# A change to a kernel

A Trainium2 kernel in raw Bass. Each change is traced through the code before it is run; then its result is given, and at the end why.

## The inputs

From the reference program:

~~~python
kernel_name = 'mk_xattn_ffn_d1_seqx_r8_f67cd1'
~~~

The reference program's inputs, by name, type and shape:

~~~text
x: float32 [16, 128, 256]
ctx_2048: float32 [16, 128, 256]
L0_xattn_ln_w: float32 [256]
L0_xattn_ln_b: float32 [256]
L0_xattn_wq: float32 [2048, 256]
L0_xattn_wq_scale: float32 []
L0_xattn_q_in_scale: float32 [256]
L0_xattn_wqx: float32 [2048, 256]
L0_xattn_wqx_scale: float32 []
L0_xattn_qx_in_scale: float32 [256]
L0_xattn_wk: float32 [1024, 256]
L0_xattn_wk_scale: float32 []
L0_xattn_k_in_scale: float32 [256]
L0_xattn_wv: float32 [1024, 256]
L0_xattn_wv_scale: float32 []
L0_xattn_v_in_scale: float32 [256]
L0_xattn_w_kv_x: float32 [2048, 256]
L0_xattn_qln_w: float32 [128]
L0_xattn_qln_b: float32 [128]
L0_xattn_kln_w: float32 [128]
L0_xattn_kln_b: float32 [128]
L0_xattn_qxln_w: float32 [128]
L0_xattn_qxln_b: float32 [128]
L0_xattn_kxln_w: float32 [128]
L0_xattn_kxln_b: float32 [128]
L0_xattn_wproj: float32 [256, 4096]
L0_xattn_proj_w_scale: float32 []
L0_xattn_proj_in_scale: float32 []
L0_xattn_proj_smooth: float32 [4096]
L0_ffn_gate_w: float32 [8, 256]
L0_ffn_w1: float32 [8, 512, 256]
L0_ffn_w2: float32 [8, 256, 512]
L0_ffn_w3: float32 [8, 512, 256]
~~~

## The kernel

This version passes the check below. Parts that the changes do not touch are left out, as marked.

~~~python
import numpy as np
import concourse.bass as bass
from concourse import mybir
from collections import namedtuple
from contextlib import ExitStack
B, S, H = 16, 128, 256
D, NH, G = 128, 16, 8
E_, F_ = 8, 512
P = 128
KC = H // P
UH = 4
UG = UH * G // NH
HALF = NH // UH
NU = 2 * HALF
QW, KW = UH * D, UG * D
NL = UH + UG
LW = NL * D
CORE, CROSS = 0, 1
R_SUM, R_T, R_LOGIT, R_TOP, R_PLACE, R_SEND0, R_SEND1 = 6, 7, 0, 1, 3, 3, 5
U_XQX, U_XT = 2, 3
L_NORM, L_QKT, L_SCORE, L_PT, L_HEAD, L_OUT = 1, 2, 3, 4, 5, 6
FC = F_ // P
T_ALL = B * S
K_TOP = 2
REG = T_ALL + P
NT = K_TOP * T_ALL // P + E_ - 1
SPARE = E_ - 1
RW = H + 2
EPS = 1e-5
FP8_MAX = 448.0
FP8_TINY = 2.0 ** -6
SCORE = float(1.0 / np.sqrt(D))
WS = 16.0
C_LNW, C_LNB, C_IN, C_SMOOTH = 0, KC, 2 * KC, 2 * KC + 4 * KC
C_LN = C_SMOOTH + 2 * NH
C_S = C_LN + 8
C_E = C_S + 6
C_BASE = C_E + E_
C_TILE = C_BASE + E_
C_P = C_TILE + NT
C_DEST = C_P + 1
NCST = C_DEST + B * K_TOP
V_Q, V_K, V_V, V_QX = range(4)
def attention(nc: bass.Bass, m, x, ctxT, wunit, wpunit, wup, wdown, gateT, tri, pads, cst, eye):
# ... lines 45 to 47 left out
    ALU, ACT, AX = mybir.AluOpType, mybir.ActivationFunctionType, mybir.AxisListType
    with ExitStack() as es:
        def sb(name, shape, dt=fp32):
            return es.enter_context(nc.sbuf_tensor(name, shape, dt))
        def ps(name, shape, dt=fp32):
            return es.enter_context(nc.psum_tensor(name, shape, dt))
        def sem(name):
            return es.enter_context(nc.semaphore(name))
# ... lines 56 to 81 left out
        raw = work[:, 0:2 * LW].rearrange("p (a n) -> p a n", a=2)
        qn = work[:, 2 * LW:].rearrange("p (a n) -> p a n", a=2)
# ... lines 84 to 87 left out
        sfac = sb("sfac", [P, NL])
        vv = sb("vv", [P, NU, KW])
        qkT = sb("qkT", [P, 2, LW])
        smax = sb("smax", [P, 2, UH])
        nmax = sb("nmax", [P, 2, UH])
        esum = sb("esum", [P, 2, UH])
        rinv = sb("rinv", [P, 2, UH])
        pp = sb("pp", [P, 2, UH, P])
        pT = sb("pT", [P, 2, UH, P])
        y32 = sb("y32", [P, 2, UH, P])
        yb = sb("yb", [P, UH * P], bf16)
        ym = sb("ym", [P, UH * P], bf16)
        ya = sb("ya", [P, UH * P], bf16)
        catq = sb("catq", [P, 2, UH * P], bf16)
# ... lines 102 to 132 left out
        ps_s = ps("ps_s", [P, 512])
# ... lines 134 to 146 left out
        def need(eng, sm, b, k):
            if isinstance(b, int):
                if NU * b + k > 0:
                    eng.wait_ge(sm, min(NU * b + k, NU * B))
            else:
                eng.wait_ge(sm, b * NU + k)
        def need_b(eng, sm, b, k=0, per=1):
            if isinstance(b, int):
                if per * (b + k) > 0:
                    eng.wait_ge(sm, per * (b + k))
            else:
                eng.wait_ge(sm, b * per + per * k)
        def live(b, k):
            return not isinstance(b, int) or 0 <= NU * b + k < B * NU
        def has(b):
            return not isinstance(b, int) or 0 <= b < B
        def batches(eng, slot):
            for b in range(2):
                for u in range(NU):
                    slot(b, u)
            with eng.Fori(2, B - 1) as b:
                for u in range(NU):
                    slot(b, u)
            for n in range(NU * (B - 1), NU * (B + 1) + R_SEND1 + 1):
                slot(n // NU, n % NU)
# ... lines 172 to 190 left out
            def expert_up(e):
                sp.dma_start(w_raw[:, e % 2, :, :].rearrange("p c n -> p (c n)"), wup[e]).then_inc((s.xw_in0, s.xw_in1)[e % 2], 16)
            def expert_down(e):
                sp.dma_start(wp_raw[:, e % 2, :, :].rearrange("p c n -> p (c n)"), wdown[e]).then_inc((s.xp_in0, s.xp_in1)[e % 2], 16)
# ... lines 195 to 215 left out
            def input_transposed(bx):
                need_b(pe, s.xc_ok, bx, 1)
                for c in range(KC):
                    last = nc.tensor.transpose(ps_kT[:, KW + c * P:KW + (c + 1) * P], xc[:, c * P:(c + 1) * P], ident[:, :])
                last.then_inc(s.xT_ok, 1)
# ... lines 221 to 261 left out
                    def project(dst, version, lo, w):
                        for c in range(KC):
                            for half, wt in enumerate((w_hi, w_lo)):
                                last = nc.tensor.matmul(dst, xq[:, version, c, :], wt[:, u, c, lo:lo + w],
                                                        start=(c == 0 and half == 0), stop=(c == KC - 1 and half == 1))
                        return last
# ... lines 268 to 328 left out
        def _(act):
            def col(i):
                return c_sb[:, i:i + 1]
            def input_evacuated(bx):
                need_b(act, s.xT_ok, bx, 1)
                need_b(act, s.xq_cross, bx, 0)
                for c in range(KC):
                    last = nc.scalar.activation(tT[:, c, :], ps_kT[:, KW + c * P:KW + (c + 1) * P], ACT.Identity,
                                                bias=col(C_LNB + c), scale=col(C_LNW + c))
                last.then_inc(s.tT_ok, 1)
            def high_parts(u):
                act.wait_ge(s.wcentred, u + 1)
                nc.scalar.activation(wp_hi[:, u, :, :], wp_raw[:, u % 2, :, :], ACT.Copy)
                nc.scalar.activation(w_hi[:, u, :, :], w_raw[:, u % 2, :, :], ACT.Copy).then_inc(s.w_hi_ok, 1)
            def expert_high_parts(n):
                e = n - NU * (B - 1) - 1
                if 0 <= e < E_:
                    act.wait_ge((s.xw_in0, s.xw_in1)[e % 2], 16 * (e // 2 + 1))
                    act.wait_ge(s.proj, NU * (B - 1) + e + 1)
                    nc.scalar.activation(w_hi[:, e, :, :], w_raw[:, e % 2, :, :], ACT.Copy, scale=WS).then_inc(s.xw_hi, 1)
                e -= L_OUT
                if 0 <= e < E_:
                    act.wait_ge((s.xp_in0, s.xp_in1)[e % 2], 16 * (e // 2 + 1))
                    act.wait_ge(s.attn, NU * (B - 1) + e + 1)
                    nc.scalar.activation(wp_hi[:, e, :, :], wp_raw[:, e % 2, :, :], ACT.Copy, scale=WS).then_inc(s.xp_hi, 1)
# ... lines 354 to 372 left out
            def slot(b, u):
                if isinstance(b, int) and b == 0 and u + 1 < NU:
                    high_parts(u + 1)
                if isinstance(b, int):
                    expert_high_parts(NU * b + u)
                if u == 1 and live(b, 0):
                    need_b(act, s.ctx_in, b, 1, 16)
                    need(act, s.proj, b, 0)
                    nc.scalar.activation(ctx_hi[:, :, :], ctx_raw[:, :, :], ACT.Copy).then_inc(s.ctx_hi_ok, 1)
                k = u - L_SCORE
                if live(b, k):
                    need(act, s.negmax, b, k + 1)
                    need(act, s.pT_ps, b, k - 1)
                    for j in range(UH):
                        last = nc.scalar.activation(pp[:, k % 2, j, :], ps_s[:, j * P:(j + 1) * P], ACT.Exp,
                                                    bias=nmax[:, k % 2, j:j + 1], scale=SCORE,
                                                    accum_out=esum[:, k % 2, j:j + 1])
                    last.then_inc(s.exped, 1)
                if live(b, u):
                    need(act, s.proj, b, u + 1)
                    need(act, s.normed, b, u - 1)
                    need(act, s.squared, b, u - 1)
                    need(act, s.heads, b, u - NU + 1)
                    nc.scalar.activation(raw[:, u % 2, 0:QW], ps_q[:, :], ACT.Copy)
                    nc.scalar.activation(raw[:, u % 2, QW:LW], ps_kv[:, 0:KW], ACT.Copy)
                    nc.scalar.activation(vv[:, u, :], ps_kv[:, KW:2 * KW], ACT.Copy).then_inc(s.copied, 1)
                k = u - L_PT
                if live(b, k):
                    need(act, s.pT_ps, b, k + 1)
                    need(act, s.heads, b, k - 1)
                    nc.scalar.activation(pT[:, k % 2, :, :], ps_pT[:, :], ACT.Copy).then_inc(s.pT_ok, 1)
                k = u - L_QKT
                if live(b, k):
                    o = C_LN + 4 * (1 if k % NU >= HALF else 0)
                    need(act, s.qkT_ps, b, k + 1)
                    need(act, s.scores, b, k - 1)
                    nc.scalar.activation(qkT[:, k % 2, 0:QW], ps_qT[:, :], ACT.Identity, bias=col(o + 1), scale=col(o))
                    nc.scalar.activation(qkT[:, k % 2, QW:LW], ps_kT[:, 0:KW], ACT.Identity, bias=col(o + 3),
                                         scale=col(o + 2)).then_inc(s.qkT_ok, 1)
                    if u == U_XT and has(b + 1):
                        input_evacuated(b + 1)
                routing(b, u)
                k = u - L_HEAD
                if live(b, k):
                    need(act, s.heads, b, k + 1)
                    need(act, s.clipped, b, k - 1)
                    for j in range(UH):
                        h = (k % NU) * UH + j
                        last = nc.scalar.activation(y32[:, k % 2, j, :], ps_o[:, j * P:(j + 1) * P], ACT.Copy,
                                                    scale=rsm[:, h:h + 1])
                    last.then_inc(s.y_ok, 1)
            act.wait_ge(s.c_in, 32)
            act.wait_ge(s.rsm_ok, 2)
# ... lines 426 to 429 left out
        def _(dve):
            def scaled(dst, src, col_, **kw):
                return nc.vector.tensor_scalar(dst, src, col_, None, ALU.mult, **kw)
            def col(i):
                return c_sb[:, i:i + 1]
            def weights(u):
# ... lines 436 to 449 left out
                if u >= 2:
                    dve.wait_ge(s.wcentred, u - 1)
                nc.vector.tensor_scalar(w_mean[:, i, :], w_sum[:, i, :], 1.0 / D, None, ALU.mult).then_inc(s.wmeaned, 1)
            def low_parts(u):
                dve.wait_ge(s.w_hi_ok, u + 1)
                nc.vector.tensor_tensor(w_lo[:, u, :, :], w_raw[:, u % 2, :, :], w_hi[:, u, :, :], ALU.subtract).then_inc(s.w_lo_ok, 1)
            def expert_low_parts(n):
                e = n - NU * (B - 1) - 1
                if 0 <= e < E_:
                    dve.wait_ge(s.xw_hi, e + 1)
                    nc.vector.scalar_tensor_tensor(out=w_lo[:, e, :, :], in0=w_raw[:, e % 2, :, :], scalar=WS, in1=w_hi[:, e, :, :],
                                                   op0=ALU.mult, op1=ALU.subtract).then_inc(s.xw_lo, 1)
                e -= L_OUT
                if 0 <= e < E_:
                    dve.wait_ge(s.xp_hi, e + 1)
                    nc.vector.scalar_tensor_tensor(out=wp_lo[:, e, :, :], in0=wp_raw[:, e % 2, :, :], scalar=WS, in1=wp_hi[:, e, :, :],
                                                   op0=ALU.mult, op1=ALU.subtract).then_inc(s.xp_lo, 1)
            def statistics(b):
                need_b(dve, s.h_ok, b, 0)
                nc.vector.memset(mark[:, :], 0.0)
                nc.vector.bn_stats(hst[:, :], h_all[:, b - 1, :]).then_inc(s.h_st, 1)
                need_b(dve, s.h_st, b, 0)
                nc.vector.memset(mark[:, :], 0.0)
                nc.vector.bn_aggr(hmv[:, :], hst[:, :]).then_inc(s.h_mv, 1)
                need_b(dve, s.h_mv, b, 0)
                nc.vector.tensor_scalar(hr[:, 0:1], hmv[:, 1:2], EPS, None, ALU.add).then_inc(s.h_var, 1)
            def choice(b):
                need_b(dve, s.lg_ok, b, -1)
                nc.vector.memset(mark[:, :], 0.0)
                nc.vector.max(top[:, :], lg[:, :]).then_inc(s.top_ok, 1)
                need_b(dve, s.top_ok, b, -1)
                need_b(dve, s.ed_ok, b, -2)
                nc.vector.tensor_tensor(dl[:, :], top[:, 1:2], top[:, 0:1], ALU.subtract).then_inc(s.dl_ok, 1)
                nc.vector.max_index(topi[:, :], top[:, :], lg[:, :]).then_inc(s.topi_ok, 1)
                need_b(dve, s.topi_ok, b, -1)
# ... lines 485 to 487 left out
                nc.vector.tensor_tensor(chosen[:, :, :], topf[:, 0:K_TOP].unsqueeze(2).to_broadcast(shape),
                                        c_sb[:, C_E:C_E + E_].unsqueeze(1).to_broadcast(shape), ALU.is_equal).then_inc(s.chosen_ok, 1)
                need_b(dve, s.chosen_ok, b, -1)
                nc.vector.tensor_tensor(member[:, :], chosen[:, 0, :], chosen[:, 1, :], ALU.add).then_inc(s.member_ok, 1)
            def placing(b):
                need_b(dve, s.rank_ok, b, -1)
                nc.vector.tensor_tensor(place[:, :], rank[:, 0, :], cntb[:, :], ALU.add).then_inc(s.place_ok, 1)
                need_b(dve, s.ed_ok, b, -1)
                nc.vector.tensor_scalar(den[:, :], ed[:, :], 1.0, WS, ALU.add, ALU.mult).then_inc(s.den_ok, 1)
                need_b(dve, s.place_ok, b, -1)
                nc.vector.tensor_tensor(cntb[:, :], cntb[:, :], rank[:, 1, :], ALU.add).then_inc(s.count_ok, 1)
                need_b(dve, s.den_ok, b, -1)
                nc.vector.reciprocal(pr[:, 0:1], den[:, :]).then_inc(s.p0_ok, 1)
                shape = [P, K_TOP, E_]
                nc.vector.tensor_tensor(placed[:, :, :], chosen[:, :, :], place[:, :].unsqueeze(1).to_broadcast(shape),
                                        ALU.mult).then_inc(s.placed_ok, 1)
                need_b(dve, s.p0_ok, b, -1)
                nc.vector.tensor_tensor(pr[:, 1:2], pr[:, 0:1], ed[:, :], ALU.mult).then_inc(s.p1_ok, 1)
                need_b(dve, s.placed_ok, b, -1)
                nc.vector.tensor_reduce(posf[:, :], placed[:, :, :], AX.X, ALU.add).then_inc(s.posf_ok, 1)
                need_b(dve, s.p1_ok, b, -1)
                need_b(dve, s.tail1, b, -2)
                nc.vector.tensor_copy(tail[:, :, 0], pr[:, :])
                dest = c_sb[:, C_DEST:C_DEST + B * K_TOP].rearrange("p (b k) -> p b k", k=K_TOP)
                nc.vector.tensor_copy(tail[:, :, 1], dest[:, b - 2, :]).then_inc(s.tail_ok, 1)
                need_b(dve, s.posf_ok, b, -1)
                need_b(dve, s.sent1, b, -2, 16)
                nc.vector.tensor_copy(posi[:, :], posf[:, :]).then_inc(s.pos_ok, 1)
            def input_normalised(bx):
                dve.wait_ge(s.x0_in if isinstance(bx, int) and bx == 0 else s.x_in, 16)
                row = h_all[:, bx, :]
                nc.vector.bn_stats(xst[:, :], row).then_inc(s.xstat, 1)
# ... lines 520 to 522 left out
                need_b(dve, s.xmean, bx, 1)
                nc.vector.tensor_scalar(xr[:, 0:1], xmv[:, 1:2], 1.0 + EPS, EPS * EPS, ALU.mult, ALU.add).then_inc(s.xvar, 1)
                need_b(dve, s.xfac, bx, 1)
                need_b(dve, s.xT_ok, bx, 0)
                nc.vector.tensor_scalar(xc[:, :], row, xmv[:, 0:1], xr[:, 1:2], ALU.subtract, ALU.mult).then_inc(s.xc_ok, 1)
            def input_quantised(bx, versions, done):
                n = len(versions) * KC
# ... lines 530 to 533 left out
                nc.vector.tensor_tensor(xy[:, 0:n, :].rearrange("p (v c) s -> p v c s", c=KC),
                                        tT[:, :, :].unsqueeze(1).to_broadcast([P, nv, KC, P]),
                                        scales.unsqueeze(3).to_broadcast([P, nv, KC, P]), ALU.mult).then_inc(s.xdiv, 1)
                def step(sm):
                    if isinstance(bx, int):
                        dve.wait_ge(sm, 2 * bx + odd + 1)
                    else:
                        dve.wait_ge(sm, bx * 2 + (odd + 1))
                step(s.xdiv)
                nc.vector.tensor_scalar(xyb[:, 0:n, :], xy[:, 0:n, :], FP8_MAX, -FP8_MAX, ALU.min, ALU.max).then_inc(s.xclip, 1)
                step(s.xclip)
                nc.vector.tensor_scalar(xm[:, 0:n, :].bitcast(u16), xyb[:, 0:n, :].bitcast(u16), 0x7F80, None,
                                        ALU.bitwise_and).then_inc(s.xmask, 1)
                step(s.xmask)
                nc.vector.tensor_scalar(xm[:, 0:n, :], xm[:, 0:n, :], FP8_TINY, 24.0, ALU.max, ALU.mult).then_inc(s.xmagic, 1)
                step(s.xmagic)
                nc.vector.tensor_tensor(xs[:, 0:n, :], xyb[:, 0:n, :], xm[:, 0:n, :], ALU.add).then_inc(s.xadd, 1)
                step(s.xadd)
                if done is s.xq_core:
# ... lines 553 to 557 left out
                dst = dst.rearrange("p v c s -> p (v c) s")
                nc.vector.tensor_tensor(dst, xs[:, 0:n, :], xm[:, 0:n, :], ALU.subtract).then_inc(done, 1)
            def slot(b, u):
                if isinstance(b, int) and b == 0:
                    if u + 1 < NU:
                        low_parts(u + 1)
                    if u + 2 < NU:
                        weights(u + 2)
                if isinstance(b, int):
                    expert_low_parts(NU * b + u)
                if u == R_TOP and has(b - 2):
                    choice(b)
                if u == R_T and has(b - 1):
                    need_b(dve, s.h_fac, b, 0)
                    need_b(dve, s.sent1, b, -1, 16)
                    need_b(dve, s.x2T_ps, b, -1)
                    nc.vector.tensor_scalar(row[:, 0:H], h_all[:, b - 1, :], hmv[:, 0:1], hr[:, 1:2], ALU.subtract,
                                            ALU.mult).then_inc(s.x2_ok, 1)
                k = u - L_SCORE
                if live(b, k):
                    need(dve, s.scores, b, k + 1)
                    nc.vector.tensor_reduce(smax[:, k % 2, :], ps_s[:, :].rearrange("p (h t) -> p h t", t=P), AX.X,
                                            ALU.max).then_inc(s.maxed, 1)
                    need(dve, s.maxed, b, k + 1)
                    need(dve, s.exped, b, k - 1)
                    nc.vector.tensor_scalar(nmax[:, k % 2, :], smax[:, k % 2, :], -SCORE, None, ALU.mult).then_inc(s.negmax, 1)
                if u == R_SUM and has(b - 1):
                    need(dve, s.attn, b, 0)
                    h = h_all[:, b - 1, :]
                    nc.vector.scalar_tensor_tensor(out=h, in0=ps_y[:, 0:H], scalar=psc[:, :], in1=h,
                                                   op0=ALU.mult, op1=ALU.add).then_inc(s.h_ok, 1)
                    statistics(b)
                k = u - L_OUT
                if live(b, k):
                    need(dve, s.y_ok, b, k + 1)
                    nc.vector.tensor_scalar(yb[:, :], y32[:, k % 2, :, :].rearrange("p h t -> p (h t)"), FP8_MAX, -FP8_MAX,
                                            ALU.min, ALU.max).then_inc(s.clipped, 1)
                    need(dve, s.clipped, b, k + 1)
                    nc.vector.tensor_scalar(ym[:, :].bitcast(u16), yb[:, :].bitcast(u16), 0x7F80, None,
                                            ALU.bitwise_and).then_inc(s.masked, 1)
                    need(dve, s.masked, b, k + 1)
                    nc.vector.tensor_scalar(ym[:, :], ym[:, :], FP8_TINY, 24.0, ALU.max, ALU.mult).then_inc(s.magic, 1)
                    need(dve, s.magic, b, k + 1)
                    nc.vector.tensor_tensor(ya[:, :], yb[:, :], ym[:, :], ALU.add).then_inc(s.added, 1)
                    need(dve, s.added, b, k + 1)
                    need(dve, s.attn, b, k - 1)
                    nc.vector.tensor_tensor(catq[:, k % 2, :], ya[:, :], ym[:, :], ALU.subtract).then_inc(s.catq_ok, 1)
                kn = u - L_NORM
                kind = CROSS if kn % NU >= HALF else CORE
                if live(b, kn):
                    need(dve, s.squared, b, kn + 1)
                    nc.vector.tensor_reduce(ssum[:, :], sq[:, :].rearrange("p (h d) -> p h d", d=D), AX.X,
                                            ALU.add).then_inc(s.summed, 1)
                    need(dve, s.summed, b, kn + 1)
                    need(dve, s.fac, b, kn)
                    nc.vector.scalar_tensor_tensor(out=svar[:, :], in0=ssum[:, :], scalar=1.0 / D, in1=epsw[:, kind, :],
                                                   op0=ALU.mult, op1=ALU.add).then_inc(s.var, 1)
                k = u - L_SCORE
                if live(b, k):
                    need(dve, s.exped, b, k + 1)
                    need(dve, s.probs, b, k - 1)
                    nc.vector.reciprocal(rinv[:, k % 2, :], esum[:, k % 2, :]).then_inc(s.inverted, 1)
                if live(b, kn):
                    need(dve, s.fac, b, kn + 1)
                    need(dve, s.qkT_ps, b, kn - 1)
                    nc.vector.tensor_tensor(qn[:, kn % 2, :].rearrange("p (h d) -> p h d", d=D),
                                            raw[:, kn % 2, :].rearrange("p (h d) -> p h d", d=D),
                                            sfac[:, :].unsqueeze(2).to_broadcast([P, NL, D]), ALU.mult).then_inc(s.normed, 1)
                if u == R_PLACE and has(b - 2):
                    placing(b)
                if u == U_XQX and has(b):
                    input_quantised(b, [V_QX], s.xq_cross)
                    if has(b + 1):
                        input_normalised(b + 1)
                if u == 5 and has(b + 1):
                    input_quantised(b + 1, [V_Q, V_K, V_V], s.xq_core)
            dve.wait_ge(s.c_in, 32)
            nc.vector.reciprocal(rsm[:, :], c_sb[:, C_SMOOTH:C_SMOOTH + 2 * NH])
            nc.vector.reciprocal(rin[:, :], c_sb[:, C_IN:C_IN + 4 * KC])
            nc.vector.tensor_tensor(psc[:, :], col(C_S + 4), col(C_S + 5), ALU.mult)
            nc.vector.memset(ws[:, CROSS, UH:NL], 1.0)
            for kind, lo, n, c in ((CORE, 0, UH, C_S), (CORE, UH, UG, C_S + 1), (CROSS, 0, UH, C_S + 3)):
                last = nc.vector.tensor_copy(ws[:, kind, lo:lo + n], col(c).to_broadcast([P, n]))
            last.then_inc(s.rsm_ok, 1)
            dve.wait_ge(s.rsm_ok, 1)
            nc.vector.tensor_scalar(rsm[:, 0:NH], rsm[:, 0:NH], col(C_S + 2), None, ALU.mult).then_inc(s.rsm_ok, 1)
            nc.vector.tensor_tensor(epsw[:, :, :], ws[:, :, :], ws[:, :, :], ALU.mult).then_inc(s.setup, 1)
            dve.wait_ge(s.setup, 1)
            nc.vector.reciprocal(epsw[:, :, :], epsw[:, :, :]).then_inc(s.setup, 1)
            dve.wait_ge(s.setup, 2)
            nc.vector.tensor_scalar(epsw[:, :, :], epsw[:, :, :], EPS, None, ALU.mult).then_inc(s.setup, 1)
            dve.wait_ge(s.setup, 3)
            nc.vector.tensor_copy(cntb[:, :], c_sb[:, C_BASE:C_BASE + E_]).then_inc(s.setup, 1)
# ... lines 651 to 659 left out
            dve.wait_ge(s.count_ok, B)
            nc.vector.tensor_scalar(padf[:, :], cntb[:, :], col(C_P), None, ALU.add).then_inc(s.padf_ok, 1)
            dve.wait_ge(s.padf_ok, 1)
            nc.vector.tensor_copy(padi[:, :], padf[:, :]).then_inc(s.padi_ok, 1)
        @block.gpsimd
        def _(pool):
            def input_factor(bx):
                need_b(pool, s.xvar, bx, 1)
                nc.gpsimd.tensor_tensor(xr[:, 1:2], xr[:, 0:1], neghalf[:, 0:1], ALU.pow).then_inc(s.xfac, 1)
            def send(k, done):
                nc.gpsimd.tensor_tensor(pmark[:, k:k + 1], neghalf[:, 0:1], neghalf[:, 0:1], ALU.mult)
                nc.gpsimd.indirect_dma_start(out=m.rows[:, :], out_offset=bass.IndirectOffsetOnAxis(ap=posi[:, k:k + 1], axis=0),
                                             in_=row[:, :], in_offset=None).then_inc(done, 16)
            def centred(u):
                pool.wait_ge(s.wmeaned, u + 1)
                for c in range(KC):
                    v = w_raw[:, u % 2, c, 0:LW].rearrange("p (h d) -> p h d", d=D)
                    m = w_mean[:, u % 2, c * NL:(c + 1) * NL].unsqueeze(2).to_broadcast([P, NL, D])
                    last = nc.gpsimd.tensor_tensor(v, v, m, ALU.subtract)
                last.then_inc(s.wcentred, 1)
            def low_parts(u):
                pool.wait_ge(s.w_hi_ok, u + 1)
                nc.gpsimd.tensor_tensor(wp_lo[:, u, :, :], wp_raw[:, u % 2, :, :], wp_hi[:, u, :, :], ALU.subtract).then_inc(s.wp_lo_ok, 1)
            def slot(b, u):
                if isinstance(b, int) and b == 0:
                    if u + 1 < NU:
                        low_parts(u + 1)
                    if u + 2 < NU:
                        centred(u + 2)
                k = u - L_NORM
                if live(b, k):
                    need(pool, s.var, b, k + 1)
                    need(pool, s.normed, b, k)
                    nc.gpsimd.tensor_tensor(sfac[:, :], svar[:, :], neghalf[:, :], ALU.pow).then_inc(s.fac, 1)
                if u == R_SUM and has(b - 1):
                    need_b(pool, s.h_var, b, 0)
                    nc.gpsimd.tensor_tensor(hr[:, 1:2], hr[:, 0:1], neghalf[:, 0:1], ALU.pow).then_inc(s.h_fac, 1)
                if u == 1 and live(b, 0):
                    need_b(pool, s.ctx_hi_ok, b, 1)
                    nc.gpsimd.tensor_tensor(ctx_lo[:, :, :], ctx_raw[:, :, :], ctx_hi[:, :, :], ALU.subtract).then_inc(s.ctx_ok, 1)
                k = u - L_SCORE
                if live(b, k):
                    need(pool, s.inverted, b, k + 1)
                    need(pool, s.exped, b, k + 1)
                    nc.gpsimd.tensor_tensor(pp[:, k % 2, :, :], pp[:, k % 2, :, :],
                                            rinv[:, k % 2, :].unsqueeze(2).to_broadcast([P, UH, P]),
                                            ALU.mult).then_inc(s.probs, 1)
                if live(b, u):
                    need(pool, s.copied, b, u + 1)
                    need(pool, s.summed, b, u)
                    nc.gpsimd.tensor_tensor(sq[:, :], raw[:, u % 2, :], raw[:, u % 2, :], ALU.mult).then_inc(s.squared, 1)
                if u == U_XQX and has(b + 1):
                    input_factor(b + 1)
                if u == R_SEND0 and has(b - 2):
                    need_b(pool, s.tail0, b, -1)
                    need_b(pool, s.pos_ok, b, -1)
                    send(0, s.sent0)
                if u == R_SEND1 and has(b - 2):
                    need_b(pool, s.tail1, b, -1)
                    send(1, s.sent1)
# ... lines 720 to 727 left out
            pool.wait_ge(s.pads_in, 16)
            pool.wait_ge(s.sent0, 16 * B)
            pool.wait_ge(s.sent1, 16 * B)
            for e in range(E_):
                nc.gpsimd.indirect_dma_start(out=m.rows[:, :], out_offset=bass.IndirectOffsetOnAxis(ap=padi[:, e:e + 1], axis=0),
                                             in_=padrow[:, e, :], in_offset=None).then_inc(s.pads_sent, 16)
            pool.wait_ge(s.pads_sent, 16 * E_)
def experts(nc: bass.Bass, m, out):
    fp32, f16, i32 = mybir.dt.float32, mybir.dt.float16, mybir.dt.int32
    ALU, ACT, AX = mybir.AluOpType, mybir.ActivationFunctionType, mybir.AxisListType
    R = 4
    L_UP, L_HT, L_DOWN = 1, 2, 3
    LAST = NT + L_DOWN
    ROUNDS = NT // R
    with ExitStack() as es:
        def sb(name, shape, dt=fp32):
            return es.enter_context(nc.sbuf_tensor(name, shape, dt))
        def ps(name, shape, dt=fp32):
            return es.enter_context(nc.psum_tensor(name, shape, dt))
# ... lines 747 to 751 left out
        past = sb("t_past", [P, NT, E_])
        jump = sb("t_jump", [P, NT, E_])
        expf = sb("t_expf", [P, NT])
        rowf = sb("t_rowf", [P, NT])
        rowg = sb("t_rowg", [P, NT])
        expi = sb("t_expi", [P, NT], i32)
        rowi = sb("t_rowi", [P, NT], i32)
        xg = sb("t_xg", [P, R, RW])
        xT_hi = sb("t_xT_hi", [P, 2, KC, P], f16)
        xT_lo = sb("t_xT_lo", [P, 2, KC, P], f16)
        sg = sb("t_sg", [P, 2, F_])
        hf = sb("t_hf", [P, 2, F_])
        hT_hi = sb("t_hT_hi", [P, 2, FC, P], f16)
        hT_lo = sb("t_hT_lo", [P, 2, FC, P], f16)
        y = sb("t_y", [P, R, H])
        dest = sb("t_dest", [P, R], i32)
        pmark = sb("t_mark", [P, 1])
        yy = sb("t_yy", [P, R, K_TOP, H])
        ps_x = ps("t_ps_x", [P, 512])
        ps_g = [ps(f"t_ps_g{i}", [P, F_]) for i in range(2)]
        ps_u = [ps(f"t_ps_u{i}", [P, F_]) for i in range(2)]
        ps_h = ps("t_ps_h", [P, F_])
        ps_d = ps("t_ps_d", [P, 512])
        names = ("cnt_ok half_ok tiles_ok scan0 scan1 scan2 skip_ok past_ok jump_ok expf_ok rowf_ok rowg_ok exp_ok row_ok "
                 "in0 in1 in2 in3 xT_ps x_hi x_lo g_ok u_ok silu h_ok hT_ps h_hi h_lo down y_ok dest_ok marked sent "
                 "y_in0 y_in1 y_in2 y_in3 sum0 sum1 stored").split()
        s = namedtuple("Semaphores", names)(*[es.enter_context(nc.semaphore("t_" + name)) for name in names])
        x_in = (s.in0, s.in1, s.in2, s.in3)
        y_in = (s.y_in0, s.y_in1, s.y_in2, s.y_in3)
        def need(eng, sm, r, k, per=1):
            if isinstance(r, int):
                if R * r + k > 0:
                    eng.wait_ge(sm, per * min(R * r + k, NT))
            else:
                eng.wait_ge(sm, r * (R * per) + per * k)
        def live(r, k):
            return not isinstance(r, int) or 0 <= R * r + k < NT
        def at(r, k):
            return R * r + k if isinstance(r, int) else r * R + k
        def rounds(eng, slot, last):
            for n in range(2 * R):
                slot(n // R, n % R)
            with eng.Fori(2, ROUNDS) as r:
                for u in range(R):
                    slot(r, u)
            for n in range(R * ROUNDS, last):
                slot(n // R, n % R)
        block = es.enter_context(nc.Block())
        @block.sync
        def _(sp):
            def slot(r, u):
                if live(r, u):
                    start = sp.value_load(rowi[0:1, bass.ds(at(r, u), 1)], min_val=0, max_val=E_ * REG + (SPARE - 1) * P)
                    need(sp, s.sent, r, u - R + 1, 16)
                    sp.dma_start(xg[:, u, :], m.rows[bass.ds(start, P), :]).then_inc(x_in[u], 16)
            sp.wait_ge(s.row_ok, 1)
            rounds(sp, slot, NT)
            sp.wait_ge(s.sent, 16 * NT)
            src = m.ybuf[0:K_TOP * T_ALL, :].rearrange("(k b s) d -> b s k d", k=K_TOP, b=B)
            for b in range(B):
                if b >= R:
                    sp.wait_ge(s.sum1, b - R + 1)
                sp.dma_start(yy[:, b % R, :, :], src[b]).then_inc(y_in[b % R], 16)
        @block.tensor
        def _(pe):
            def slot(r, u):
                k = u - L_UP
                if live(r, k):
                    e = pe.value_load(expi[0:1, bass.ds(at(r, k), 1)], min_val=0, max_val=E_ - 1)
                    need(pe, s.x_hi, r, k + 1)
                    need(pe, s.x_lo, r, k + 1)
                    need(pe, s.h_ok, r, k - 1)
                    for first, bank, done in ((0, ps_g, s.g_ok), (1, ps_u, s.u_ok)):
                        for c in range(KC):
                            for i, (a, w) in enumerate(((xT_hi, m.w_hi), (xT_lo, m.w_hi), (xT_hi, m.w_lo))):
                                last = nc.tensor.matmul(bank[k % 2][:, :], a[:, k % 2, c, :], w[:, e, first, c * F_:(c + 1) * F_],
                                                        start=(c == 0 and i == 0), stop=(c == KC - 1 and i == 2))
                        last.then_inc(done, 1)
                if live(r, u):
                    pe.wait_ge(x_in[u], (r + 1) * 16) if isinstance(r, int) else pe.wait_ge(x_in[u], r * 16 + 16)
                    need(pe, s.x_lo, r, u)
                    for c in range(KC):
                        last = nc.tensor.transpose(ps_x[:, c * P:(c + 1) * P], xg[:, u, c * P:(c + 1) * P], m.ident[:, :])
                    last.then_inc(s.xT_ps, 1)
                k = u - L_HT
                if live(r, k):
                    need(pe, s.h_ok, r, k + 1)
                    need(pe, s.h_lo, r, k)
                    for f in range(FC):
                        last = nc.tensor.transpose(ps_h[:, f * P:(f + 1) * P], hf[:, k % 2, f * P:(f + 1) * P], m.ident[:, :])
                    last.then_inc(s.hT_ps, 1)
                k = u - L_DOWN
                if live(r, k):
                    e = pe.value_load(expi[0:1, bass.ds(at(r, k), 1)], min_val=0, max_val=E_ - 1)
                    need(pe, s.h_lo, r, k + 1)
                    need(pe, s.h_hi, r, k + 1)
                    need(pe, s.y_ok, r, k)
                    for f in range(FC):
                        for i, (a, w) in enumerate(((hT_hi, m.wp_hi), (hT_lo, m.wp_hi), (hT_hi, m.wp_lo))):
                            last = nc.tensor.matmul(ps_d[:, 0:H], a[:, k % 2, f, :], w[:, e, f, :],
                                                    start=(f == 0 and i == 0), stop=(f == FC - 1 and i == 2))
                    last.then_inc(s.down, 1)
            pe.wait_ge(s.exp_ok, 1)
            rounds(pe, slot, LAST)
        @block.scalar
        def _(act):
            def slot(r, u):
                k = u - L_UP
                if live(r, k):
                    need(act, s.g_ok, r, k + 1)
                    need(act, s.h_ok, r, k - 1)
                    nc.scalar.activation(sg[:, k % 2, :], ps_g[k % 2][:, :], ACT.Silu, scale=1.0 / WS).then_inc(s.silu, 1)
                if live(r, u):
                    need(act, s.xT_ps, r, u + 1)
                    need(act, s.u_ok, r, u - 1)
                    nc.scalar.activation(xT_hi[:, u % 2, :, :], ps_x[:, 0:KC * P].rearrange("p (c s) -> p c s", c=KC),
                                         ACT.Copy).then_inc(s.x_hi, 1)
                k = u - L_HT
                if live(r, k):
                    need(act, s.hT_ps, r, k + 1)
                    need(act, s.down, r, k - 1)
                    nc.scalar.activation(hT_hi[:, k % 2, :, :], ps_h[:, :].rearrange("p (f s) -> p f s", f=FC),
                                         ACT.Copy).then_inc(s.h_hi, 1)
                k = u - L_DOWN
                if live(r, k):
                    need(act, s.down, r, k + 1)
                    need(act, s.sent, r, k - R + 1, 16)
                    nc.scalar.activation(y[:, k % R, :], ps_d[:, 0:H], ACT.Copy, scale=xg[:, k % R, H:H + 1]).then_inc(s.y_ok, 1)
            rounds(act, slot, LAST)
            for b in range(B):
                act.wait_ge(s.sum1, b + 1)
                act.dma_start(out[b], m.h_all[:, b, :]).then_inc(s.stored, 16)
            act.wait_ge(s.stored, 16 * B)
        @block.vector
        def _(dve):
            def c(lo, n):
                return m.c_sb[:, lo:lo + n]
            nc.vector.tensor_tensor(cnt[:, :], m.cntb[:, :], c(C_BASE, E_), ALU.subtract).then_inc(s.cnt_ok, 1)
            dve.wait_ge(s.cnt_ok, 1)
            nc.vector.tensor_scalar(half[:, :], cnt[:, :], 1.0 / P, 0.5 - 0.5 / P, ALU.mult, ALU.add).then_inc(s.half_ok, 1)
            dve.wait_ge(s.half_ok, 1)
            nc.vector.tensor_scalar(tiles[:, :], half[:, :], 2.0 ** 23, 2.0 ** 23, ALU.add, ALU.subtract).then_inc(s.tiles_ok, 1)
            dve.wait_ge(s.tiles_ok, 1)
            nc.vector.tensor_scalar(skip[:, :], tiles[:, :], -float(P), float(REG), ALU.mult, ALU.add).then_inc(s.skip_ok, 1)
            src = tiles
            for i, done in enumerate((s.scan0, s.scan1, s.scan2)):
                d = 1 << i
                nc.vector.tensor_copy(scan[i][:, 0:d], src[:, 0:d])
                nc.vector.tensor_tensor(scan[i][:, d:E_], src[:, d:E_], src[:, 0:E_ - d], ALU.add).then_inc(done, 1)
                dve.wait_ge(done, 1)
                src = scan[i]
            shape = [P, NT, E_]
            nc.vector.tensor_tensor(past[:, :, :], src[:, :].unsqueeze(1).to_broadcast(shape),
                                    c(C_TILE, NT).unsqueeze(2).to_broadcast(shape), ALU.is_le).then_inc(s.past_ok, 1)
            dve.wait_ge(s.past_ok, 1)
            dve.wait_ge(s.skip_ok, 1)
            nc.vector.tensor_tensor(jump[:, :, :], past[:, :, :], skip[:, :].unsqueeze(1).to_broadcast(shape), ALU.mult).then_inc(s.jump_ok, 1)
            nc.vector.tensor_reduce(expf[:, :], past[:, :, :], AX.X, ALU.add).then_inc(s.expf_ok, 1)
            dve.wait_ge(s.jump_ok, 1)
            nc.vector.tensor_reduce(rowf[:, :], jump[:, :, :], AX.X, ALU.add).then_inc(s.rowf_ok, 1)
            dve.wait_ge(s.rowf_ok, 1)
            nc.vector.scalar_tensor_tensor(out=rowg[:, :], in0=c(C_TILE, NT), scalar=float(P), in1=rowf[:, :],
                                           op0=ALU.mult, op1=ALU.add).then_inc(s.rowg_ok, 1)
            dve.wait_ge(s.rowg_ok, 1)
            nc.vector.tensor_copy(rowi[:, :], rowg[:, :]).then_inc(s.row_ok, 1)
            dve.wait_ge(s.expf_ok, 1)
            nc.vector.tensor_scalar(expi[:, :], expf[:, :], float(E_ - 1), None, ALU.min).then_inc(s.exp_ok, 1)
            def slot(r, u):
                k = u - L_UP
                if live(r, k):
                    need(dve, s.silu, r, k + 1)
                    need(dve, s.u_ok, r, k + 1)
                    need(dve, s.hT_ps, r, k - 1)
                    nc.vector.scalar_tensor_tensor(out=hf[:, k % 2, :], in0=sg[:, k % 2, :], scalar=1.0 / WS, in1=ps_u[k % 2][:, :],
                                                   op0=ALU.mult, op1=ALU.mult).then_inc(s.h_ok, 1)
                if live(r, u):
                    need(dve, s.x_hi, r, u + 1)
                    nc.vector.tensor_tensor(xT_lo[:, u % 2, :, :], ps_x[:, 0:KC * P].rearrange("p (c s) -> p c s", c=KC),
                                            xT_hi[:, u % 2, :, :], ALU.subtract).then_inc(s.x_lo, 1)
                k = u - L_HT
                if live(r, k):
                    need(dve, s.h_hi, r, k + 1)
                    nc.vector.tensor_tensor(hT_lo[:, k % 2, :, :], ps_h[:, :].rearrange("p (f s) -> p f s", f=FC),
                                            hT_hi[:, k % 2, :, :], ALU.subtract).then_inc(s.h_lo, 1)
                k = u - L_DOWN
                if live(r, k):
                    nc.vector.tensor_copy(dest[:, k % R:k % R + 1], xg[:, k % R, H + 1:H + 2]).then_inc(s.dest_ok, 1)
            rounds(dve, slot, LAST)
            for b in range(B):
                dve.wait_ge(y_in[b % R], 16 * (b // R + 1))
                h = m.h_all[:, b, :]
                nc.vector.tensor_tensor(h, h, yy[:, b % R, 0, :], ALU.add).then_inc(s.sum0, 1)
                dve.wait_ge(s.sum0, b + 1)
                nc.vector.tensor_tensor(h, h, yy[:, b % R, 1, :], ALU.add).then_inc(s.sum1, 1)
        @block.gpsimd
        def _(pool):
            def slot(r, u):
                k = u - L_DOWN
                if live(r, k):
                    need(pool, s.y_ok, r, k + 1)
                    need(pool, s.dest_ok, r, k + 1)
                    need(pool, s.marked, r, k)
                    nc.gpsimd.tensor_tensor(pmark[:, 0:1], m.ident[:, 0:1], m.ident[:, 0:1], ALU.mult).then_inc(s.marked, 1)
                    nc.gpsimd.indirect_dma_start(out=m.ybuf[:, :], out_offset=bass.IndirectOffsetOnAxis(ap=dest[:, k % R:k % R + 1], axis=0),
                                                 in_=y[:, k % R, :], in_offset=None).then_inc(s.sent, 16)
            rounds(pool, slot, LAST)
def build(nc: bass.Bass, x, ctxT, wunit, wpunit, wup, wdown, gateT, tri, pads, cst, eye, out):
    fp32, f16 = mybir.dt.float32, mybir.dt.float16
    with ExitStack() as es:
        def sb(name, shape, dt=fp32):
            return es.enter_context(nc.sbuf_tensor(name, shape, dt))
        names = "h_all ident c_sb w_hi w_lo wp_hi wp_lo cntb rows ybuf"
        m = namedtuple("Memory", names)(
            sb("h_all", [P, B, H]),
            sb("ident", [P, P]),
            sb("c_sb", [P, NCST]),
            sb("w_hi", [P, NU, KC, QW + 2 * KW], f16),
            sb("w_lo", [P, NU, KC, QW + 2 * KW], f16),
            sb("wp_hi", [P, NU, UH, H], f16),
            sb("wp_lo", [P, NU, UH, H], f16),
            sb("cntb", [P, E_]),
            nc.dram_tensor("rows", (E_ * REG + SPARE * P, RW), fp32).ap(),
            nc.dram_tensor("ybuf", (K_TOP * T_ALL + (E_ + SPARE) * P, H), fp32).ap(),
        )
        attention(nc, m, x, ctxT, wunit, wpunit, wup, wdown, gateT, tri, pads, cst, eye)
        experts(nc, m, out)
def _layout(a):
    def chunks(w):
        o, i = w.shape
        return w.T.reshape(i // P, P, o).transpose(1, 0, 2)
    A = {k.replace("L0_xattn_", ""): np.asarray(v) for k, v in a.items()}
# ... lines 983 to 992 left out
    down = [chunks(A["L0_ffn_w2"][e]).reshape(P, -1) for e in range(E_)]
    def cols(v):
        return v.reshape(-1, P).T
# ... lines 996 to 999 left out
    def const(v):
        return np.broadcast_to(np.asarray(v, np.float32), (P, len(v)))
    dest = np.arange(K_TOP)[None, None] * T_ALL + np.arange(B)[None, :, None] * S + np.arange(P)[:, None, None]
# ... lines 1003 to 1013 left out
def kernel(**inputs):
# ... lines 1015 to 1018 left out
    for name, a in _layout(inputs).items():
        a = np.ascontiguousarray(a)
        arrays[f"in_{name}"] = a
        args[name] = nc.dram_tensor(f"in_{name}", a.shape, mybir.dt.from_np(a.dtype), kind="ExternalInput").ap()
    args["out"] = nc.dram_tensor("out_0", (B, S, H), mybir.dt.float32, kind="ExternalOutput").ap()
# ... lines 1024 to 1027 left out
~~~

## The check

Each version is built for the chip and then run in the instruction-level simulator with its race detector on. The run must end, and the outputs must be finite and agree with the reference within bounds. A version can fail by a data race, a semaphore race, a deadlock, NaN or inf, wrong values, a read of memory that it has not written, or a refusal by the build. The simulator fills memory that was never written with NaN and refuses most reads of bytes that still belong to an earlier tile.

## Change 1, to the kernel above

~~~diff
--- before.py
+++ after.py
@@ -573,56 +573,61 @@
                     need_b(dve, s.x2T_ps, b, -1)
                     nc.vector.tensor_scalar(row[:, 0:H], h_all[:, b - 1, :], hmv[:, 0:1], hr[:, 1:2], ALU.subtract,
                                             ALU.mult).then_inc(s.x2_ok, 1)
-                k = u - L_SCORE
-                if live(b, k):
-                    need(dve, s.scores, b, k + 1)
-                    nc.vector.tensor_reduce(smax[:, k % 2, :], ps_s[:, :].rearrange("p (h t) -> p h t", t=P), AX.X,
-                                            ALU.max).then_inc(s.maxed, 1)
-                    need(dve, s.maxed, b, k + 1)
-                    need(dve, s.exped, b, k - 1)
-                    nc.vector.tensor_scalar(nmax[:, k % 2, :], smax[:, k % 2, :], -SCORE, None, ALU.mult).then_inc(s.negmax, 1)
+                k = u - L_QKT
+                if live(b, k):
+                    need(dve, s.fac, b, k + 1)
+                    need(dve, s.qkT_ps, b, k - 1)
+                    nc.vector.tensor_tensor(qn[:, k % 2, :].rearrange("p (h d) -> p h d", d=D),
+                                            raw[:, k % 2, :].rearrange("p (h d) -> p h d", d=D),
+                                            sfac[:, :].unsqueeze(2).to_broadcast([P, NL, D]), ALU.mult).then_inc(s.normed, 1)
                 if u == R_SUM and has(b - 1):
                     need(dve, s.attn, b, 0)
                     h = h_all[:, b - 1, :]
                     nc.vector.scalar_tensor_tensor(out=h, in0=ps_y[:, 0:H], scalar=psc[:, :], in1=h,
                                                    op0=ALU.mult, op1=ALU.add).then_inc(s.h_ok, 1)
-                    statistics(b)
-                k = u - L_OUT
-                if live(b, k):
-                    need(dve, s.y_ok, b, k + 1)
-                    nc.vector.tensor_scalar(yb[:, :], y32[:, k % 2, :, :].rearrange("p h t -> p (h t)"), FP8_MAX, -FP8_MAX,
+                ko, ks, kv = u - L_OUT, u - L_SCORE, u - L_NORM
+                kind = CROSS if kv % NU >= HALF else CORE
+                if live(b, ko):
+                    need(dve, s.y_ok, b, ko + 1)
+                    nc.vector.tensor_scalar(yb[:, :], y32[:, ko % 2, :, :].rearrange("p h t -> p (h t)"), FP8_MAX, -FP8_MAX,
                                             ALU.min, ALU.max).then_inc(s.clipped, 1)
-                    need(dve, s.clipped, b, k + 1)
+                if live(b, ks):
+                    need(dve, s.scores, b, ks + 1)
+                    nc.vector.tensor_reduce(smax[:, ks % 2, :], ps_s[:, :].rearrange("p (h t) -> p h t", t=P), AX.X,
+                                            ALU.max).then_inc(s.maxed, 1)
+                if live(b, ko):
+                    need(dve, s.clipped, b, ko + 1)
                     nc.vector.tensor_scalar(ym[:, :].bitcast(u16), yb[:, :].bitcast(u16), 0x7F80, None,
                                             ALU.bitwise_and).then_inc(s.masked, 1)
-                    need(dve, s.masked, b, k + 1)
+                if live(b, ks):
+                    need(dve, s.maxed, b, ks + 1)
+                    need(dve, s.exped, b, ks - 1)
+                    nc.vector.tensor_scalar(nmax[:, ks % 2, :], smax[:, ks % 2, :], -SCORE, None, ALU.mult).then_inc(s.negmax, 1)
+                if live(b, ko):
+                    need(dve, s.masked, b, ko + 1)
                     nc.vector.tensor_scalar(ym[:, :], ym[:, :], FP8_TINY, 24.0, ALU.max, ALU.mult).then_inc(s.magic, 1)
-                    need(dve, s.magic, b, k + 1)
-                    nc.vector.tensor_tensor(ya[:, :], yb[:, :], ym[:, :], ALU.add).then_inc(s.added, 1)
-                    need(dve, s.added, b, k + 1)
-                    need(dve, s.attn, b, k - 1)
-                    nc.vector.tensor_tensor(catq[:, k % 2, :], ya[:, :], ym[:, :], ALU.subtract).then_inc(s.catq_ok, 1)
-                kn = u - L_NORM
-                kind = CROSS if kn % NU >= HALF else CORE
-                if live(b, kn):
-                    need(dve, s.squared, b, kn + 1)
+                if live(b, kv):
+                    need(dve, s.squared, b, kv + 1)
                     nc.vector.tensor_reduce(ssum[:, :], sq[:, :].rearrange("p (h d) -> p h d", d=D), AX.X,
                                             ALU.add).then_inc(s.summed, 1)
-                    need(dve, s.summed, b, kn + 1)
-                    need(dve, s.fac, b, kn)
+                if live(b, ko):
+                    need(dve, s.magic, b, ko + 1)
+                    nc.vector.tensor_tensor(ya[:, :], yb[:, :], ym[:, :], ALU.add).then_inc(s.added, 1)
+                if live(b, kv):
+                    need(dve, s.summed, b, kv + 1)
+                    need(dve, s.fac, b, kv)
                     nc.vector.scalar_tensor_tensor(out=svar[:, :], in0=ssum[:, :], scalar=1.0 / D, in1=epsw[:, kind, :],
                                                    op0=ALU.mult, op1=ALU.add).then_inc(s.var, 1)
-                k = u - L_SCORE
-                if live(b, k):
-                    need(dve, s.exped, b, k + 1)
-                    need(dve, s.probs, b, k - 1)
-                    nc.vector.reciprocal(rinv[:, k % 2, :], esum[:, k % 2, :]).then_inc(s.inverted, 1)
-                if live(b, kn):
-                    need(dve, s.fac, b, kn + 1)
-                    need(dve, s.qkT_ps, b, kn - 1)
-                    nc.vector.tensor_tensor(qn[:, kn % 2, :].rearrange("p (h d) -> p h d", d=D),
-                                            raw[:, kn % 2, :].rearrange("p (h d) -> p h d", d=D),
-                                            sfac[:, :].unsqueeze(2).to_broadcast([P, NL, D]), ALU.mult).then_inc(s.normed, 1)
+                if live(b, ko):
+                    need(dve, s.added, b, ko + 1)
+                    need(dve, s.attn, b, ko - 1)
+                    nc.vector.tensor_tensor(catq[:, ko % 2, :], ya[:, :], ym[:, :], ALU.subtract).then_inc(s.catq_ok, 1)
+                if live(b, ks):
+                    need(dve, s.exped, b, ks + 1)
+                    need(dve, s.probs, b, ks - 1)
+                    nc.vector.reciprocal(rinv[:, ks % 2, :], esum[:, ks % 2, :]).then_inc(s.inverted, 1)
+                if u == R_SUM and has(b - 1):
+                    statistics(b)
                 if u == R_PLACE and has(b - 2):
                     placing(b)
                 if u == U_XQX and has(b):
@@ -764,6 +769,7 @@
         hT_hi = sb("t_hT_hi", [P, 2, FC, P], f16)
         hT_lo = sb("t_hT_lo", [P, 2, FC, P], f16)
         y = sb("t_y", [P, R, H])
+        meta = sb("t_meta", [P, R, 2])
         dest = sb("t_dest", [P, R], i32)
         pmark = sb("t_mark", [P, 1])
         yy = sb("t_yy", [P, R, K_TOP, H])
@@ -773,11 +779,12 @@
         ps_h = ps("t_ps_h", [P, F_])
         ps_d = ps("t_ps_d", [P, 512])
         names = ("cnt_ok half_ok tiles_ok scan0 scan1 scan2 skip_ok past_ok jump_ok expf_ok rowf_ok rowg_ok exp_ok row_ok "
-                 "in0 in1 in2 in3 xT_ps x_hi x_lo g_ok u_ok silu h_ok hT_ps h_hi h_lo down y_ok dest_ok marked sent "
+                 "in0 in1 in2 in3 xT_ps x_hi x_lo g_ok u_ok silu h_ok hT_ps h_hi h_lo down y_ok meta_ok dest_ok marked sent0 sent1 sent2 sent3 "
                  "y_in0 y_in1 y_in2 y_in3 sum0 sum1 stored").split()
         s = namedtuple("Semaphores", names)(*[es.enter_context(nc.semaphore("t_" + name)) for name in names])
         x_in = (s.in0, s.in1, s.in2, s.in3)
         y_in = (s.y_in0, s.y_in1, s.y_in2, s.y_in3)
+        sent = (s.sent0, s.sent1, s.sent2, s.sent3)
         def need(eng, sm, r, k, per=1):
             if isinstance(r, int):
                 if R * r + k > 0:
@@ -802,11 +809,13 @@
             def slot(r, u):
                 if live(r, u):
                     start = sp.value_load(rowi[0:1, bass.ds(at(r, u), 1)], min_val=0, max_val=E_ * REG + (SPARE - 1) * P)
-                    need(sp, s.sent, r, u - R + 1, 16)
+                    need(sp, s.xT_ps, r, u - R + 1)
+                    need(sp, s.meta_ok, r, u - R + 1)
                     sp.dma_start(xg[:, u, :], m.rows[bass.ds(start, P), :]).then_inc(x_in[u], 16)
             sp.wait_ge(s.row_ok, 1)
             rounds(sp, slot, NT)
-            sp.wait_ge(s.sent, 16 * NT)
+            for i in range(R):
+                sp.wait_ge(sent[i], 16 * ((NT - i + R - 1) // R))
             src = m.ybuf[0:K_TOP * T_ALL, :].rearrange("(k b s) d -> b s k d", k=K_TOP, b=B)
             for b in range(B):
                 if b >= R:
@@ -875,8 +884,10 @@
                 k = u - L_DOWN
                 if live(r, k):
                     need(act, s.down, r, k + 1)
-                    need(act, s.sent, r, k - R + 1, 16)
-                    nc.scalar.activation(y[:, k % R, :], ps_d[:, 0:H], ACT.Copy, scale=xg[:, k % R, H:H + 1]).then_inc(s.y_ok, 1)
+                    uses = r + k // R
+                    if not isinstance(r, int) or uses > 0:
+                        act.wait_ge(sent[k % R], uses * 16)
+                    nc.scalar.activation(y[:, k % R, :], ps_d[:, 0:H], ACT.Copy, scale=meta[:, k % R, 0:1]).then_inc(s.y_ok, 1)
             rounds(act, slot, LAST)
             for b in range(B):
                 act.wait_ge(s.sum1, b + 1)
@@ -926,6 +937,9 @@
                                                    op0=ALU.mult, op1=ALU.mult).then_inc(s.h_ok, 1)
                 if live(r, u):
                     need(dve, s.x_hi, r, u + 1)
+                    need(dve, s.y_ok, r, u - R + 1)
+                    need(dve, s.dest_ok, r, u - R + 1)
+                    nc.vector.tensor_copy(meta[:, u, :], xg[:, u, H:RW]).then_inc(s.meta_ok, 1)
                     nc.vector.tensor_tensor(xT_lo[:, u % 2, :, :], ps_x[:, 0:KC * P].rearrange("p (c s) -> p c s", c=KC),
                                             xT_hi[:, u % 2, :, :], ALU.subtract).then_inc(s.x_lo, 1)
                 k = u - L_HT
@@ -935,7 +949,8 @@
                                             hT_hi[:, k % 2, :, :], ALU.subtract).then_inc(s.h_lo, 1)
                 k = u - L_DOWN
                 if live(r, k):
-                    nc.vector.tensor_copy(dest[:, k % R:k % R + 1], xg[:, k % R, H + 1:H + 2]).then_inc(s.dest_ok, 1)
+                    need(dve, s.meta_ok, r, k + 1)
+                    nc.vector.tensor_copy(dest[:, k % R:k % R + 1], meta[:, k % R, 1:2]).then_inc(s.dest_ok, 1)
             rounds(dve, slot, LAST)
             for b in range(B):
                 dve.wait_ge(y_in[b % R], 16 * (b // R + 1))
@@ -953,7 +968,7 @@
                     need(pool, s.marked, r, k)
                     nc.gpsimd.tensor_tensor(pmark[:, 0:1], m.ident[:, 0:1], m.ident[:, 0:1], ALU.mult).then_inc(s.marked, 1)
                     nc.gpsimd.indirect_dma_start(out=m.ybuf[:, :], out_offset=bass.IndirectOffsetOnAxis(ap=dest[:, k % R:k % R + 1], axis=0),
-                                                 in_=y[:, k % R, :], in_offset=None).then_inc(s.sent, 16)
+                                                 in_=y[:, k % R, :], in_offset=None).then_inc(sent[k % R], 16)
             rounds(pool, slot, LAST)
 def build(nc: bass.Bass, x, ctxT, wunit, wpunit, wup, wdown, gateT, tri, pads, cst, eye, out):
     fp32, f16 = mybir.dt.float32, mybir.dt.float16
~~~

### Trace

1. The diff in order, no judgement.
 - Attention, vector slot: the `qn` product (`normed`) goes from unit u-1 late in the slot to unit u-2 near its head. The clip chain (`yb`, `ym`, `ya`, `catq`), the score maximum (`smax`, `nmax`), the variance (`ssum`, `svar`) and `rinv` are interleaved. `statistics(b)` moves behind `inverted`.
 - Experts, allocation: new `meta` [P, 4, 2] fp32; new `meta_ok`; `sent` split into `sent0`..`sent3`.
 - Sync: the reload of `xg` waits on `xT_ps` and `meta_ok`; the final wait is four waits.
 - Scalar: `y` waits on `sent[k % R]`, and its scale is `meta[:, k % R, 0:1]`.
 - Vector: new copy `xg` to `meta`; `dest` is written from `meta`.
 - Pool: the scatter increments `sent[k % R]`.

2. Constants: UG = 2, NL = 6, LW = 768, NU = 8, NT = 39, ROUNDS = 9, LAST = 42. `meta` takes 32 bytes per partition, small growth. Part of the attention allocation and parts of the tensor slot are left out, so `work`'s other views and the tensor engine's order within a slot are not judged.

3. Delayed `normed`: does anything use `sfac`, `raw` or `qn` too early? In slot u, `need(dve, s.fac, b, k + 1)` with k = u-2 asks for factor u-2. Pool makes it in its slot u-1, after `var` u-2 (vector slot u-1). Pool's next write of `sfac`, for u-1, has `need(pool, s.normed, b, k)`, meaning units 0..u-2 are normed. Scalar's `raw[:, u % 2]` write waits for `normed` of units 0..u-2, exactly the earlier user of that half. For u = 9, unit 7 is normed at the head of vector slot 9, and scalar overwrites half 1 only after that. `qn` half reuse is held by `need(dve, s.qkT_ps, b, k - 1)`. These lines close the buffers.

4. Does the reordered slot form a cycle? Slot 14 (b = 1, u = 6): `normed` 12 needs pool slot 13. `attn` at 8 means unit 7, whose `catq` was issued in vector slot 13. `y_ok` for unit 8 is scalar slot 13. `scores` 11 leads to `negmax`, then scalar's exp 11, then `exped` for `rinv`. `squared` 13 is pool slot 13. Pool slot 14 does `fac` 13 (needs `var` 13, before `rinv` in the vector slot), then `h_fac`, which waits for `h_var` at the slot's end, and only then `probs` 11. Nothing the vector engine awaits before `statistics` comes from pool after `h_fac`: `probs, b, ks - 1` means unit 9, pool slot 12. No cycle in the printed lines.

5. Are the interleaved chains still guarded? The Trainium skill says the vector pipeline's drain does not make a same-engine read after write safe, so each step must wait. `clipped`, `masked`, `magic`, `added`, `maxed` and `summed` are each still waited before their consumer. `nmax` still waits for `exped`, and `statistics` starts with `need_b(dve, s.h_ok, b, 0)`. Closed.

6. `xg` reload. Tile n = 4r+u loads after `xT_ps` and `meta_ok` reach n-3, so tile n-4 has been transposed and its last two columns copied. Remaining readers of `xg`: the transpose (columns 0:H) and the `meta` copy (H:RW). The scale and `dest` now read `meta`. The copy waits for `x_hi` n+1, which follows `xT_ps`, which follows `x_in[u]`, so the data has landed. Each `x_in` has one load outstanding.

7. `meta` itself. For tile n, the write waits for `y_ok` and `dest_ok` at n-3, so both readers of tile n-4 are done. Scalar's read of tile k at slot k+3 needs `down` k+1, a chain going back through `x_lo`, which the vector engine issues after the `meta` copy and whose `need(pe, s.x_lo, r, k + 1)` wait stands ahead of the matmuls. As for strict completion of the copy, in-order vector execution puts it before `x_lo`. The `dest` copy has its own `need(dve, s.meta_ok, r, k + 1)`.

8. `sent` counts. For tile t, `uses = r + k // R` is t // 4, so `y` of tile t waits until tile t-4 has been sent. In round r = 2, u = 0: k = -3, slot 1, uses 1, tile 5; `sent1` must be 16, tile 1. Final waits: 10, 10, 10, 9 scatters, total 39. Both agree. One scatter per semaphore is in flight, because tile t's scatter needs `y_ok` t+1.

9. Cycle in the experts? Vector slot n waits for `y_ok` of tile n-4, made in scalar slot n-1 from `down` n-4 (tensor slot n-1), from `h_lo` n-4 (vector slot n-2). All earlier; no deadlock.

10. `dest`: who protects `dest[:, k % R]` from the new write while the scatter of tile k-4 still needs it as offsets? Formerly the load of `xg` tile k waited for `sent` of tile k-4, and the `dest` copy read that `xg`, so the reload wait carried the protection. That wait is removed. What remains in vector slot k+3 before the copy: `y_ok` from the `meta` copy of tile k+3, count (k+3)-3 = k, so tiles 0..k-1. `y` of k-1 waited only for the scatter of k-5.

11. With numbers: k = 4, vector slot 7. The `meta` copy of tile 7 needs `y_ok` ≥ 4, tiles 0..3. Those four `y` writes have uses = 0 and no `sent` wait at all. Then `hf` 6, `x_lo` 7, `hT_lo` 5, and `need(dve, s.meta_ok, r, k + 1)` at 5, the vector engine's own count. The copy then writes `dest[:, 0:1]`. The scatter of tile 0 uses `ap=dest[:, 0:1]`, and its completion is first awaited by scalar's `y` 4, in scalar slot 7, after `h_hi` 5 in that slot.

12. Could another path bring pool's progress to the vector engine? `marked` is waited by pool alone. `h_hi` 5 sits ahead of `y` 4 in scalar's program and requires `down` 4, i.e. tiles 0..3. `x_hi` 7 is likewise ahead of `y` 4. `down` waits on `y_ok`, not on `sent`. Sync no longer waits on `sent` inside the loop. So nothing shows that pool has even issued the scatter of tile 0, and reading the offsets at issue would not restore the order. Middle trip k = 20: `y` 19 knows tile 15 sent, while the conflicting scatter is tile 16. Last, k = 38: scatter 34 known from `y` 38 only, not yet awaited. The gap is one tile on every reuse.

13. The `y` rows remain protected by scalar's `sent[k % R]` wait; `dest_ok` orders only the forward direction, the write before its own scatter.

14. Weighing: the attention reordering closes in the printed lines, and the counts and deadlock checks close. The unguarded overwrite of `dest` is an ordering missing on every schedule, so the race detector should meet it at tile 4. Wrong scatter destinations would need pool to lag by several tiles and are less likely to be met first. Forecast: a data race on `dest` between the vector copy and the earlier tile's indirect scatter.

Verdict before the run: it fails with a data race (chance of passing: 8 in 100).

### Result

The version failed with a data race.

~~~text
RaceCondition: Single-core race (core 0)
WRITE(t_dest) without proper synchronization with prior op READ(t_dest) that updates t_sent0 to 16, but this WRITE only waited on t_sent0 >= 0.
Prior Instruction I-7393 :  PL DMACopy out=[dt.float32@ybuf_set:[[256, 6016], [1, 256]]] in=[dt.float32@t_y_set:[[1024, 128], [1, 256]], dt.int32@t_dest_set:[[4, 128], [1, 1]], R[Pool_last_index_7391]] queue=qPoolDynamic mode=Copy oob_is_err=True cce_op=AluOpType.bypass single_packet=False ant_dge_precooked=False  update:S[t_sent0]+=16
Current Instruction I-7193 : DVE TensorCopy wait:S[t_meta_ok]>=5 out=[dt.int32@t_dest_set:[[4, 128], [1, 1]]] in=[dt.float32@t_meta_set+1:[[8, 128], [1, 1]]]  update:S[t_dest_ok]++1
~~~

## Trying a fix

Steps 10 and 11 found it: I-7193 is the `dest` copy of tile 4 (`t_meta_ok` >= 5), and I-7393 is tile 0's scatter, whose 16 on `t_sent0` the copy never awaited. The vector engine must await the slot's previous scatter before overwriting its offsets.

~~~diff
--- before.py
+++ after.py
@@ -951,4 +951,7 @@
                 if live(r, k):
                     need(dve, s.meta_ok, r, k + 1)
+                    uses = r + k // R
+                    if not isinstance(r, int) or uses > 0:
+                        dve.wait_ge(sent[k % R], uses * 16)
                     nc.vector.tensor_copy(dest[:, k % R:k % R + 1], meta[:, k % R, 1:2]).then_inc(s.dest_ok, 1)
             rounds(dve, slot, LAST)
~~~

For tile k the new wait asks for k // 4 scatters on its slot's semaphore, exactly those through tile k-4. Tile k's own scatter follows `dest_ok`, so its increment comes after this wait. Tile k-4's scatter needs only `y_ok` and `dest_ok` through tile k-4, both from earlier slots, so no cycle forms. At tile 38 the count is 144, which nine scatters reach. The remaining risk is a second fault in later tiles or the ending that the first one hid. Chance of passing: 91 in 100.

The patched version passed the check.

The run confirms that the wait closes the race and that the counts and the ending hold in the simulator; the patched version was not run on a chip. The order is real and no wider than needed, and keeps the whole change. It gives up the vector engine's freedom to run ahead of the old scatter. The forecast's "needs only `y_ok` and `dest_ok`" omits Pool's own wait on `marked`, which closes no cycle.

## Why change 1 failed

An indirect DMA reads its offset tile as well as its data, so both must stay until it is known to be complete, which in this kernel the full 16 on its semaphore shows. Before the change, `need(sp, s.sent, r, u - R + 1, 16)` held back the reload of `xg`, and `dest` was copied from that `xg`.

On a chip nothing in the code orders the overwrite either. Harm needs Pool to lag until the scatter's offsets are still unread; then rows would go to another tile's destinations (not run).

The trace in hindsight. The forecast before the first run was right. Steps 10 and 11 decided it.

Two details are false, and neither touches the verdict. Step 11 puts `hf` 6 after the `meta` copy of tile 7, but the vector slot issues `hf` first. Step 12's "The gap is one tile on every reuse" fails for k = 38: vector slot 41 has no `h_hi` wait, the last one, for tile 38 in slot 40, follows only `y` 36, and so the scatters of tiles 33 and 34 are both not known finished.

Step 2 set aside the tensor engine's left-out order, on which step 4's result also leans. The patched version, which keeps the attention reordering and the `meta` buffer, settles those doubts for the simulator.

To carry over. When a change moves a semaphore wait or stages data through a new buffer, list every buffer the old wait protected through a chain of reads, and check that an indirect DMA's offset tile still waits for that DMA's completion before reuse.
